# A change to a kernel

A Trainium2 kernel in Tile for eight cores. Each change is traced through the code before it is run; then its result is given, and at the end why.

## The inputs

From the reference program:

~~~python
kernel_name = 'mk_xattn_seq_d2_seqx_r2_c9be3d'
~~~

The reference program's inputs, by name, type and shape, before any split over the cores:

~~~text
x: bfloat16 [8, 100, 512]
ctx_1024: bfloat16 [8, 722, 512]
L0_xattn_wq: bfloat16 [512, 512]
L0_xattn_bq: bfloat16 [512]
L0_xattn_wk: bfloat16 [512, 512]
L0_xattn_bk: bfloat16 [512]
L0_xattn_wv: bfloat16 [512, 512]
L0_xattn_bv: bfloat16 [512]
L0_xattn_wo: bfloat16 [512, 512]
L0_xattn_bo: bfloat16 [512]
L0_xattn_ln1_g: bfloat16 [512]
L0_xattn_ln1_b: bfloat16 [512]
L0_xattn_ln2_g: bfloat16 [512]
L0_xattn_ln2_b: bfloat16 [512]
L0_xattn_w1: bfloat16 [512, 2048]
L0_xattn_b1: bfloat16 [2048]
L0_xattn_w2: bfloat16 [2048, 512]
L0_xattn_b2: bfloat16 [512]
L1_xattn_Wq: bfloat16 [512, 1024]
L1_xattn_Wk: bfloat16 [512, 1024]
L1_xattn_Wv: bfloat16 [512, 1024]
L1_xattn_Wfc: bfloat16 [1024, 512]
L1_xattn_gamma: bfloat16 [512]
L1_xattn_beta: bfloat16 [512]
~~~

## The kernel

This version passes the check below.

~~~python
from concourse import mybir
from concourse.libnrt import PhysicalAddress, get_dma_mask_from_physical, logical_to_physical_core_id
BF = mybir.dt.bfloat16
F32 = mybir.dt.float32
ACT = mybir.ActivationFunctionType
OP = mybir.AluOpType
AX = mybir.AxisListType
ENG = mybir.EngineType
SQ, SK, E = 100, 722, 512
SKP = 768
KT = 6
KN = [128] * 5 + [82]
TABLE = "natural_log_exp_and_others"
def input_shard_spec():
    b = ("core_a", "core_b", "hbm")
    return {"x": (b, None, None), "ctx_1024": (b, None, None)}
def kernel(tc, ins, outs):
    nc = tc.nc
    from contextlib import ExitStack
    from itertools import chain
    with ExitStack() as es:
        cst = es.enter_context(tc.sbuf_pool(name="cst", bufs=1))
        wk_ = es.enter_context(tc.sbuf_pool(name="work", bufs=3))
        pools = {}
        def psum(wide, narrow):
            if pools:
                pools["stack"].close()
            st = pools["stack"] = es.enter_context(ExitStack())
            pools["p1"] = st.enter_context(tc.psum_pool(name=f"p{wide}{len(names)}", bufs=wide, reuse_waits="tile"))
            pools["s"] = st.enter_context(tc.psum_pool(name=f"s{wide}{len(names)}", bufs=narrow, reuse_waits="tile"))
            names.append(wide)
        names = []
        es.enter_context(tc.manual_schedule(engines={ENG.PE, ENG.Activation, ENG.DVE, ENG.SP}))
        psum(2, 4)
        def T(shape, dt, name):
            return cst.tile(shape, dt, name=name)
        def P1T():
            return pools["p1"].tile([128, 2, 512], F32, name="p1")
        def S(shape=(128, 512), dt=F32):
            return pools["s"].tile(list(shape), dt, name="s")
        craw = T([128, KT, E], BF, "craw")
        xs = T([128, E], BF, "xs")
        ctx = ins["ctx_1024"]
        nc.sync.dma_start(out=craw[:, 0, :], in_=ctx[0, 0:128, :])
        nc.scalar.dma_start(out=craw[:, 1, :], in_=ctx[0, 128:256, :])
        nc.scalar.dma_start(out=craw[:, 2, :], in_=ctx[0, 256:384, :])
        nc.scalar.dma_start(out=craw[:, 3:5, :], in_=ctx[0, 384:640, :].rearrange("(t p) d -> p t d", p=128))
        def wtile(key, kt, n):
            return T([128, kt, n], BF, "w_" + key), ins[key][:, :].rearrange("(k p) n -> p k n", p=128)
        wk, wk_d = wtile("L0_xattn_wk", 4, 512)
        wq, wq_d = wtile("L0_xattn_wq", 4, 512)
        wv, wv_d = wtile("L0_xattn_wv", 4, 512)
        wo, wo_d = wtile("L0_xattn_wo", 4, 512)
        w1, w1_d = wtile("L0_xattn_w1", 4, 2048)
        w2, w2_d = wtile("L0_xattn_w2", 16, 512)
        Wk = [T([128, 4, 512], BF, f"Wk{i}") for i in range(2)]
        Wk_d = ins["L1_xattn_Wk"][:, :].rearrange("(k p) n -> p k n", p=128)
        Wq, Wq_d = wtile("L1_xattn_Wq", 4, 1024)
        Wv, Wv_d = wtile("L1_xattn_Wv", 4, 1024)
        Wf, Wf_d = wtile("L1_xattn_Wfc", 8, 512)
        for i in range(2):
            nc.sync.dma_start(out=Wv[:, 2 * i : 2 * i + 2, 0:512], in_=Wv_d[:, 2 * i : 2 * i + 2, 0:512])
        nc.sync.dma_start(out=craw[:82, 5, :], in_=ctx[0, 640:722, :])
        nc.sync.dma_start(out=xs[:SQ, :], in_=ins["x"][0, :, :])
        nc.sync.dma_start(out=Wk[0][:], in_=Wk_d[:, :, 0:512])
        nc.sync.dma_start(out=wk[:], in_=wk_d)
        prmA = T([8, 128], BF, "prmA")
        prmC = T([12, 128], BF, "prmC")
        prmB = T([24, 128], BF, "prmB")
        for i, nme in enumerate(["ln1_g", "ln1_b"]):
            nc.scalar.dma_start(out=prmA[4 * i : 4 * i + 4, :], in_=ins["L0_xattn_" + nme][:].rearrange("(a b) -> a b", b=128))
        nc.scalar.preload_act_table_set(TABLE)
        ident = T([128, 128], BF, "ident")
        nc.gpsimd.memset(ident[:], 0.0)
        nc.gpsimd.affine_select(
            out=ident[:], in_=ident[:], compare_op=OP.not_equal, fill=1.0, base=0, pattern=[[-1, 128]], channel_multiplier=1
        )
        ones = T([1, 128], BF, "ones")
        nc.gpsimd.memset(ones[:], 1.0)
        eps_t = {}
        for e in (1e-5, 1e-6):
            t = T([128, 1], F32, "eps%d" % len(eps_t))
            nc.gpsimd.memset(t[:], e)
            eps_t[e] = t
        mv = T([128, KT + 1, 2], F32, "mv")
        nc.gpsimd.memset(mv[:], 1.0)
        cn = T([128, KT, E], BF, "cn")
        nc.gpsimd.memset(cn[64:128, 5, :], 0.0)
        for i, nme in enumerate(["bk", "bq", "bv"]):
            nc.gpsimd.dma_start(out=prmC[4 * i : 4 * i + 4, :], in_=ins["L0_xattn_" + nme][:].rearrange("(a b) -> a b", b=128))
        def bload(key):
            t = T([128, E], BF, "b_" + key)
            nc.gpsimd.dma_start(out=t[:], in_=ins[key][:].partition_broadcast(128))
            return t
        for i, (nme, r0, nr) in enumerate([("ln2_g", 0, 4), ("ln2_b", 4, 4), ("b1", 8, 16)]):
            nc.gpsimd.dma_start(out=prmB[r0 : r0 + nr, :], in_=ins["L0_xattn_" + nme][:].rearrange("(a b) -> a b", b=128))
        K0T = T([128, 4, SKP], BF, "K0T")
        QP = 112
        Q0T = T([128, 4, QP], BF, "Q0T")
        V0 = T([128, KT, 16, 33], BF, "V0")
        K1T = T([128, 8, SKP], BF, "K1T")
        V1 = T([128, KT, 16, 65], BF, "V1")
        Q1T = T([128, 8, QP], BF, "Q1T")
        nc.gpsimd.memset(Q0T[:, :, SQ:QP], 0.0)
        nc.gpsimd.memset(Q1T[:, :, SQ:QP], 0.0)
        nc.gpsimd.memset(K1T[:, :, SK:SKP], 0.0)
        nc.gpsimd.memset(V0[:, :, :, 32:33], 1.0)
        nc.gpsimd.memset(V1[:, :, :, 64:65], 1.0)
        sel1 = T([128, 128], BF, "sel1")
        nc.gpsimd.memset(sel1[:], 0.0)
        for r in range(2):
            nc.gpsimd.memset(sel1[64 * r : 64 * r + 1, :], 1.0)
        NM = 4
        ms = []
        for i in range(NM):
            m = T([128, 128], BF, f"m{i}")
            nc.gpsimd.memset(m[:], 0.0)
            ms.append(m)
        NP = 4
        pTs = []
        for i in range(NP):
            p = T([128, 2, KT, 128], BF, f"pT{i}")
            nc.gpsimd.memset(p[:, :, :, SQ:128], 0.0)
            pTs.append(p)
        xps = []
        for i in range(3):
            t = T([QP, 2, SKP], BF, f"xp{i}")
            nc.gpsimd.memset(t[:, :, SK:SKP], 0.0)
            xps.append(t)
        def rstd_of(out, var, eps):
            nc.scalar.activation(out, var, ACT.Ln, bias=eps_t[eps][: var.shape[0], :])
            nc.scalar.activation(out, out, ACT.Exp, scale=-0.5)
        PARTS = [(0, 256), (256, 256)]
        every = [T([128, 8, w], BF, f"every{c0}") for c0, w in PARTS]
        for t in every:
            nc.gpsimd.memset(t[:SQ], 0.0)
        rows = T([1, 2, E], BF, "rows")
        nc.gpsimd.dma_start(out=rows[:, 0, :], in_=ins["L0_xattn_bo"][:].unsqueeze(0))
        b2B = bload("L0_xattn_b2")
        gaB = bload("L1_xattn_gamma")
        beB = bload("L1_xattn_beta")
        st = T([128, KT + 1, 6], F32, "st")
        rs = T([128, KT + 1, 1], F32, "rs")
        xn = T([128, E], BF, "xn")
        cT = T([128, 4, SK], BF, "cT")
        nT = craw[:].rearrange("p t e -> p (t e)").rearrange("p (d k) -> p d k", d=4)
        cnT = T([128, KT, 4, 128], BF, "cnT")
        def ln_stats(i, src, n):
            nc.vector.bn_stats(st[:n, i, :], src)
            nc.vector.bn_aggr(mv[:n, i, :], st[:n, i, :])
        def ln_apply(i, dst, src, n):
            nc.vector.tensor_scalar(dst, src, mv[:n, i, 0:1], rs[:n, i, :], OP.subtract, OP.mult)
        def raw_tr(t):
            n = KN[t]
            ps = S((128, 4, 128), BF)
            for d in range(4):
                nc.tensor.transpose(ps[:, d, :n], craw[:n, t, d * 128 : (d + 1) * 128], ident[:n, :n])
            (nc.vector.tensor_copy if t < 2 else nc.scalar.copy)(cT[:, :, t * 128 : t * 128 + n], ps[:, :, :n])
        def crossbar(t0, t1):
            nc.sync.dma_start_transpose(
                out=cnT[:, t0:t1].rearrange("p t d r -> p (t d) r"), in_=cn[:, t0:t1, :].rearrange("p t e -> p (t e)")
            )
        def affine(t0, d, act=False):
            dst = nT[:, d, t0 * 128 : t0 * 128 + 256].rearrange("p (t r) -> p t r", r=128)
            src = cnT[:, t0 : t0 + 2, d, :]
            if act:
                nc.scalar.activation(dst, src, ACT.Identity, bias=B1[:, d : d + 1], scale=G1[:, d : d + 1])
            else:
                nc.vector.tensor_scalar(dst, src, G1[:, d : d + 1], B1[:, d : d + 1], OP.mult, OP.add)
        def transp4(dst, src, scale, bias):
            ps = S((128, 4, 128), BF)
            for d in range(4):
                nc.tensor.transpose(ps[:, d, :SQ], src[:SQ, d * 128 : (d + 1) * 128], ident[:SQ, :SQ])
            for d in range(4):
                nc.vector.tensor_scalar(
                    dst[:, d, :], ps[:, d, :SQ], scale[:, d : d + 1], bias[:, d : d + 1], OP.mult, OP.add
                )
        def kproj(ps, j, w, src, hf):
            for d in range(4):
                yield nc.tensor.matmul(
                    ps, w[:, d, j * 128 : (j + 1) * 128], src[:, d, hf * 361 : hf * 361 + 361], start=d == 0, stop=d == 3
                )
        def vproj(ps, t, w, src, c0):
            for d in range(4):
                yield nc.tensor.matmul(
                    ps, src[:, d, t * 128 : t * 128 + KN[t]], w[:, d, c0 : c0 + 512], start=d == 0, stop=d == 3
                )
        def run(g):
            for _ in g:
                pass
        def k1_full(j):
            ps = P1T()
            for hf in range(2):
                run(kproj(ps[:, hf, :361], j % 4, Wk[j // 4], cT, hf))
            nc.scalar.copy(K1T[:, j, 0:SK].rearrange("p (h k) -> p h k", h=2), ps[:, :, :361])
        def bank(wide):
            if wide is None:
                return S()
            return P1T()[:, 0, :] if wide is True else wide
        onv = [False]
        def evac(dst, src):
            (nc.vector.tensor_copy if onv[0] else nc.scalar.copy)(dst, src)
        def k1_half(j, hf, wide=None):
            ps = bank(wide)
            yield from kproj(ps[:, :361], j % 4, Wk[j // 4], cT, hf)
            evac(K1T[:, j, hf * 361 : hf * 361 + 361], ps[:, :361])
        def k0_half(j, hf, wide=None):
            ps = bank(wide)
            yield from kproj(ps[:, :361], j, wk, nT, hf)
            if onv[0]:
                nc.vector.tensor_scalar(
                    K0T[:, j, hf * 361 : hf * 361 + 361], ps[:, :361], BK[:, j : j + 1], None, OP.add
                )
            else:
                nc.scalar.activation(
                    K0T[:, j, hf * 361 : hf * 361 + 361], ps[:, :361], ACT.Identity, bias=BK[:, j : j + 1]
                )
        def v1_half(t, hf, wide=None):
            n = KN[t]
            ps = bank(wide)
            yield from vproj(ps[:n, :], t, Wv, cT, hf * 512)
            evac(V1[:n, t, hf * 8 : hf * 8 + 8, 0:64], ps[:n, :].rearrange("p (h e) -> p h e", e=64))
        def v0_one(t, _, wide=None):
            n = KN[t]
            ps = bank(wide)
            yield from vproj(ps[:n, :], t, wv, nT, 0)
            evac(V0[:n, t, :, 0:32], ps[:n, :].rearrange("p (h e) -> p h e", e=32))
        def q_proj(dst, w, src, g, bias, n=4):
            ps = S((128, 4, 128), F32)
            for j in range(n):
                for d in range(4):
                    nc.tensor.matmul(
                        ps[:, j, :SQ], w[:, d, (g + j) * 128 : (g + j + 1) * 128], src[:, d, :], start=d == 0, stop=d == 3
                    )
            if bias is None:
                nc.scalar.mul(dst[:, g : g + n, :SQ], ps[:, :n, :SQ], SC1)
            else:
                nc.vector.scalar_tensor_tensor(
                    dst[:, g : g + 4, :SQ],
                    ps[:, :, :SQ],
                    SC0,
                    bias.unsqueeze(2).to_broadcast([128, 4, SQ]),
                    OP.mult,
                    OP.add,
                )
        fill = []
        def unit(wide=None):
            f, a, b = fill.pop(0)
            return f(a, b, wide)
        def filler(k=1, on=False):
            onv[0] = on
            for _ in range(k):
                if fill:
                    run(unit())
            onv[0] = False
        warm = T([128, 512], BF, "warm")
        nc.vector.memset(warm[:], 0.0)
        wps = S()
        for i in range(5):
            nc.tensor.matmul(wps[:], warm[:, 0:128], warm[:])
        ln_stats(0, craw[:, 0, :], 128)
        raw_tr(0)
        raw_tr(1)
        ln_stats(1, craw[:, 1, :], 128)
        rstd_of(rs[:, 0:2, 0], mv[:, 0:2, 1], 1e-5)
        run(v1_half(0, 0))
        raw_tr(2)
        run(v1_half(1, 0))
        ln_stats(2, craw[:, 2, :], 128)
        for t in range(2):
            ln_apply(t, cn[:, t, :], craw[:, t, :], 128)
        crossbar(0, 2)
        nc.sync.dma_start(out=wq[:], in_=wq_d)
        ln_stats(3, craw[:, 3, :], 128)
        raw_tr(3)
        rstd_of(rs[:, 2:4, 0], mv[:, 2:4, 1], 1e-5)
        raw_tr(4)
        ln_stats(4, craw[:, 4, :], 128)
        for t in range(2, 4):
            ln_apply(t, cn[:, t, :], craw[:, t, :], 128)
        crossbar(2, 4)
        nc.sync.dma_start(out=wv[:], in_=wv_d)
        run(v1_half(2, 0))
        raw_tr(5)
        ln_stats(5, craw[:82, 5, :], 82)
        rstd_of(rs[:, 4:6, 0], mv[:, 4:6, 1], 1e-5)
        run(v1_half(3, 0))
        pA_ps = S((128, 32), BF)
        nc.tensor.transpose(pA_ps[:, :8], prmA[:8, :], ident[:8, :8])
        nc.tensor.transpose(pA_ps[:, 8:20], prmC[:12, :], ident[:12, :12])
        ln_stats(6, xs[:SQ, :], SQ)
        rstd_of(rs[:, 6:7, 0], mv[:, 6:7, 1], 1e-5)
        ln_apply(4, cn[:, 4, :], craw[:, 4, :], 128)
        ln_apply(5, cn[:82, 5, :], craw[:82, 5, :], 82)
        crossbar(4, 6)
        PA = T([128, 20], F32, "PA")
        nc.vector.tensor_copy(PA[:], pA_ps[:, :20])
        G1, B1, BK, BQ, BV = [PA[:, 4 * i : 4 * i + 4] for i in range(5)]
        SC0, SC1 = 1.0 / 32**0.5, 1.0 / 8.0
        nc.sync.dma_start(out=Wk[1][:], in_=Wk_d[:, :, 512:1024])
        nc.sync.dma_start(out=Wv[:, :, 512:1024], in_=Wv_d[:, :, 512:1024])
        nc.sync.dma_start(out=wo[:], in_=wo_d)
        for i in range(4):
            nc.sync.dma_start(out=w1[:, :, 512 * i : 512 * i + 512], in_=w1_d[:, :, 512 * i : 512 * i + 512])
        ln_apply(6, xn[:SQ, :], xs[:SQ, :], SQ)
        nc.vector.tensor_scalar(BQ, BQ, SC0, None, OP.mult)
        run(v1_half(4, 0))
        run(v1_half(5, 0))
        for d in range(4):
            affine(0, d)
        k1_full(0)
        xnT = T([128, 4, SQ], BF, "xnT")
        transp4(xnT, xn, G1, B1)
        for d in range(4):
            affine(2, d)
        k1_full(1)
        for d in range(4):
            affine(4, d, d % 2)
        k1_full(2)
        psum(3, 2)
        run(k0_half(0, 0))
        run(k0_half(0, 1))
        q_proj(Q0T, wq, xnT, 0, BQ)
        run(k1_half(3, 0))
        OT0 = T([128, 4, SQ], BF, "OT0")
        neg1 = T([128, 2], F32, "neg1")
        nc.gpsimd.memset(neg1[:], -1.0)
        class Attn:
            def __init__(self, L):
                self.L = L
                self.QT, self.KT_, self.V, self.OT = (Q0T, K0T, V0, OT0) if L == 0 else (Q1T, K1T, V1, None)
                self.dh = 32 if L == 0 else 64
                self.R = 4 if L == 0 else 2
                self.sel = None if L == 0 else sel1
                self.copy = nc.scalar.copy if L else nc.vector.tensor_copy
                self.mT = {}
                self.oq = None
                self.ready = None
                self.OTs = {}
                self.done = []
                self.n = 0
            def loc(self, p, k):
                h = 2 * p + k
                return h // self.R, (h % self.R) * self.dh
            def p1(self, p, k):
                j, a = self.loc(p, k)
                m = ms[p % NM]
                tl = P1T()
                for hf in range(2):
                    yield nc.tensor.matmul(
                        tl[:SQ, hf, :361],
                        self.QT[a : a + self.dh, j, :SQ],
                        self.KT_[a : a + self.dh, j, hf * 361 : hf * 361 + 361],
                    )
                nc.vector.tensor_reduce(m[:SQ, a : a + 1], tl[:SQ, :, :361], AX.XY, OP.max, negate=True)
            def mt(self, p, ps):
                m = ms[p % NM]
                nc.tensor.transpose(ps[:, :SQ], m[:SQ, :], ident[:SQ, :SQ])
            def mt_copy(self, p, ps):
                mT = wk_.tile([128, SQ], BF, name="mT")
                self.copy(mT[:], ps[:, :SQ])
                self.mT[p] = mT
            def mtfin(self, p, upto=8, copy=None):
                ps = S((128, 3, 128), BF)
                mo = cst.tile([128, 3, SQ], BF, name=f"mo{self.n}")
                self.n += 1
                lo = hi = 1
                if p is not None:
                    nc.tensor.transpose(ps[:, 0, :SQ], ms[p % NM][:SQ, :], ident[:SQ, :SQ])
                    self.mT[p] = mo[:, 0, :]
                    lo = 0
                for j, oq in [x for x in self.done if x[0] <= upto]:
                    nc.tensor.transpose(ps[:, hi, :SQ], oq[:SQ].rearrange("p h e -> p (h e)"), ident[:SQ, :SQ])
                    self.OTs[j] = mo[:, hi, :]
                    hi += 1
                self.done = [x for x in self.done if x[0] > upto]
                (copy or self.copy)(mo[:, lo:hi, :], ps[:, lo:hi, :SQ])
            def p2(self, p, k, h, s=None):
                j, a = self.loc(p, k)
                dh = self.dh
                k0, k1 = ((0, 3, 6) if k and not self.L else (0, 2, 6))[h : h + 2]
                n = k1 - k0
                if s is None:
                    s = S()
                for i in range(n):
                    kt = k0 + i
                    yield nc.tensor.matmul(
                        s[:, i * SQ : (i + 1) * SQ],
                        self.KT_[a : a + dh, j, kt * 128 : kt * 128 + 128],
                        self.QT[a : a + dh, j, :SQ],
                        start=i == 0,
                        stop=False,
                    )
                yield nc.tensor.matmul(
                    s[:, : n * SQ],
                    self.sel[a : a + dh, :],
                    self.mT[p][a : a + dh, :].unsqueeze(1).to_broadcast([dh, n, SQ]),
                    start=False,
                    stop=True,
                )
                nc.scalar.activation(
                    pTs[p % NP][:, k, k0:k1, :SQ],
                    s[:, : n * SQ].rearrange("p (k q) -> p k q", q=SQ),
                    ACT.Exp,
                )
            def av(self, p, bank=None):
                dh = self.dh
                w = dh + 1
                if bank is None:
                    bank = S()
                o = bank[:, : 2 * w].rearrange("p (k e) -> p k e", k=2)
                ready, self.ready = self.ready, None
                if ready:
                    ft = bank[:, 256:320].bitcast(BF)
                    self.fin_tr(ready, ft)
                for k in (1, 0):
                    h = 2 * p + k
                    for kt in range(KT):
                        n = KN[kt]
                        nc.tensor.matmul(
                            o[:, k, :], pTs[p % NP][:n, k, kt, :], self.V[:n, kt, h, :], start=kt == 0, stop=kt == KT - 1
                        )
                ri = wk_.tile([128, 2], F32, name="ri")
                if self.L and p < 5:
                    os = wk_.tile([128, 2, w], F32, name="os")
                    nc.scalar.copy(os[:SQ], o[:SQ])
                    oq = T([128, 2, dh], BF, f"oqd{p}")
                    nc.gpsimd.tensor_tensor(ri[:SQ, :], os[:SQ, :, dh], neg1[:SQ, :], OP.pow)
                    nc.gpsimd.tensor_tensor(
                        oq[:SQ], os[:SQ, :, 0:dh], ri[:SQ, :].unsqueeze(2).to_broadcast([SQ, 2, dh]), OP.mult
                    )
                    self.done.append((p, oq))
                    return
                if self.L:
                    nc.vector.reciprocal(ri[:SQ, :], o[:SQ, :, dh])
                    oq = T([128, 2, dh], BF, f"oqd{p}")
                    nc.vector.tensor_tensor(
                        oq[:SQ], o[:SQ, :, 0:dh], ri[:SQ, :].unsqueeze(2).to_broadcast([SQ, 2, dh]), OP.mult
                    )
                    self.done.append((p, oq))
                    return
                nc.vector.reciprocal(ri[:SQ, :], o[:SQ, :, dh])
                if p % 2 == 0:
                    self.oq = wk_.tile([128, 4, dh], BF, name="oq0")
                c = 2 * (p % 2)
                nc.vector.tensor_tensor(
                    self.oq[:SQ, c : c + 2, :],
                    o[:SQ, :, 0:dh],
                    ri[:SQ, :].unsqueeze(2).to_broadcast([SQ, 2, dh]),
                    OP.mult,
                )
                if p % 2:
                    self.ready = (p // 2, self.oq)
                if ready:
                    self.fin_copy(ready, ft)
            def fin_tr(self, ready, ps):
                nc.tensor.transpose(ps[:, :SQ], ready[1][:SQ].rearrange("p h e -> p (h e)"), ident[:SQ, :SQ])
            def fin_copy(self, ready, ps):
                j = ready[0]
                nc.vector.tensor_scalar(self.OT[:, j, :], ps[:, :SQ], BV[:, j : j + 1], None, OP.add)
            def fin(self):
                ready, self.ready = self.ready, None
                ps = S((128, 128), BF)
                self.fin_tr(ready, ps)
                self.fin_copy(ready, ps)
        def inter(*gens):
            gens = [g for g in gens if g is not None]
            while gens:
                for g in list(gens):
                    try:
                        next(g)
                    except StopIteration:
                        gens.remove(g)
        def step(*gens, n=1):
            for _ in range(n):
                for g in gens:
                    next(g, None)
        fill += [(k0_half, 1, 0), (k0_half, 1, 1)] + [(v0_one, t, 0) for t in range(KT)]
        fill += [(k0_half, j, hf) for j in (2, 3) for hf in range(2)]
        fill += [(k1_half, 3, 1)] + [(k1_half, j, hf) for j in range(4, 8) for hf in range(2)]
        fill += [(v1_half, t, 1) for t in range(KT)]
        A = Attn(0)
        mx = [T([128, 2], F32, f"mx{i}") for i in range(4)]
        def scores(b):
            tl = [P1T(), P1T()]
            for hf in range(2):
                for k in range(2):
                    j, a = A.loc(b, k)
                    nc.tensor.matmul(
                        tl[k][:QP, hf, :361],
                        A.QT[a : a + A.dh, j, :],
                        A.KT_[a : a + A.dh, j, hf * 361 : hf * 361 + 361],
                    )
            for k in range(2):
                nc.vector.tensor_reduce(mx[b % 4][:QP, k : k + 1], tl[k][:QP, :, :361], AX.XY, OP.max, negate=True)
            return tl
        def expo(b, k, tl):
            nc.scalar.activation(
                xps[b % 3][:, k, 0:SK].rearrange("p (h c) -> p h c", h=2),
                tl[k][:QP, :, :361],
                ACT.Exp,
                bias=mx[b % 4][:QP, k : k + 1],
            )
        def transpose(b, k0, k1):
            nc.sync.dma_start_transpose(
                out=pTs[b % NP][:, k0:k1].rearrange("p h k q -> p (h k) q")[:, :, :QP],
                in_=xps[b % 3][:, k0:k1, :].rearrange("p h k -> p (h k)"),
            )
        def fin():
            if A.ready:
                A.fin()
        def w2_load(b):
            nc.sync.dma_start(out=w2[:, 2 * b : 2 * b + 2, :], in_=w2_d[:, 2 * b : 2 * b + 2, :])
        def second(b, tl):
            expo(b, 1, tl)
            transpose(b, 1, 2)
            if not A.L and b < 5:
                w2_load(b)
        prev = None
        for b in range(8):
            d = b - 3
            if b:
                filler(1)
                second(b - 1, prev)
                if d >= 0:
                    A.av(d)
                else:
                    filler(1, True)
            prev = scores(b)
            if b == 0:
                run(unit(True))
            elif b < 4:
                filler(1)
            if b == 7:
                psum(2, 4)
            expo(b, 0, prev)
            transpose(b, 0, 1)
            if b == 0:
                filler(1)
        second(7, prev)
        for b in range(5, 8):
            w2_load(b)
        nc.sync.dma_start(out=Wq[:], in_=Wq_d)
        nc.sync.dma_start(out=Wf[:], in_=Wf_d)
        A.av(5)
        filler(1)
        filler(1, True)
        filler(1)
        A.av(6)
        psx = P1T()
        psx = psx[:, 0, :]
        nc.tensor.matmul(psx[:SQ, :], ident[:SQ, :SQ], xs[:SQ, :], start=True, stop=False)
        nc.tensor.matmul(psx[:SQ, :], ones[0:1, :SQ], rows[0:1, 0, :], start=False, stop=False)
        for j in range(3):
            nc.tensor.matmul(psx[:SQ, :], OT0[:, j, :], wo[:, j, :], start=False, stop=False)
        A.av(7)
        filler(1)
        A.fin()
        filler(1)
        nc.tensor.matmul(psx[:SQ, :], OT0[:, 3, :], wo[:, 3, :], start=False, stop=True)
        PB = T([128, 24], F32, "PB")
        st2 = T([128, 6], F32, "st2")
        mv2 = T([128, 2], F32, "mv2")
        rs2 = T([128, 1], F32, "rs2")
        yn = T([128, E], BF, "yn")
        nc.vector.bn_stats(st2[:SQ, :], psx[:SQ, :])
        nc.vector.bn_aggr(mv2[:SQ, :], st2[:SQ, :])
        rstd_of(rs2[:SQ, :], mv2[:SQ, 1:2], 1e-5)
        pB_ps = S((128, 24), BF)
        nc.tensor.transpose(pB_ps[:, :24], prmB[:24, :], ident[:24, :24])
        nc.vector.tensor_copy(PB[:], pB_ps[:, :24])
        filler(2)
        G2, B2, BH = PB[:, 0:4], PB[:, 4:8], PB[:, 8:24]
        nc.vector.tensor_scalar(yn[:SQ, :], psx[:SQ, :], mv2[:SQ, 0:1], rs2[:SQ, :], OP.subtract, OP.mult)
        ynT = T([128, 4, SQ], BF, "ynT")
        nc.scalar.preload_act_table(ACT.Gelu)
        transp4(ynT, yn, G2, B2)
        filler(1)
        x1b = T([128, E], BF, "x1b")
        nc.vector.tensor_tensor(x1b[:SQ, :], psx[:SQ, :], b2B[:SQ, :], OP.add)
        hT = T([128, 16, SQ], BF, "hT")
        for g in range(4):
            ps = S((128, 4, 128))
            for j in range(4):
                i = 4 * g + j
                for d in range(4):
                    nc.tensor.matmul(
                        ps[:, j, :SQ], w1[:, d, i * 128 : (i + 1) * 128], ynT[:, d, :], start=d == 0, stop=d == 3
                    )
            for j in range(4):
                i = 4 * g + j
                nc.scalar.activation(hT[:, i, :], ps[:, j, :SQ], ACT.Gelu, bias=BH[:, i : i + 1])
        ps = [S((128, 2, 128)) for _ in range(2)]
        for d in range(4):
            nc.tensor.matmul(
                ps[d // 2][:, d % 2, :SQ], x1b[:SQ, d * 128 : (d + 1) * 128], ident[:SQ, :SQ], start=d % 2 == 0, stop=False
            )
        for i in range(16):
            for d in range(4):
                nc.tensor.matmul(
                    ps[d // 2][:, d % 2, :SQ],
                    w2[:, i, d * 128 : (d + 1) * 128],
                    hT[:, i, :],
                    start=False,
                    stop=i == 15 and d % 2 == 1,
                )
        nc.scalar.preload_act_table_set(TABLE)
        x2T = T([128, 4, SQ], BF, "x2T")
        nc.vector.tensor_copy(x2T[:, 0:2, :], ps[0][:, :, :SQ])
        nc.scalar.copy(x2T[:, 2:4, :], ps[1][:, :, :SQ])
        filler(1)
        q_proj(Q1T, Wq, x2T, 0, None, 1)
        q_proj(Q1T, Wq, x2T, 1, None, 3)
        psum(3, 2)
        ND, HOLD = 5, 7
        A = Attn(1)
        def hold(late):
            for t in every:
                nc.gpsimd.tensor_copy(t[:SQ, 0, 0:4], late[:SQ, 0:4])
        def fc(j):
            nc.tensor.matmul(psz[:SQ, :], A.OTs[j], Wf[:, j, :], start=False, stop=j == 7)
        def section(b, c, mid=None):
            pa, pb = (A.p1(b, 0), A.p1(b, 1)) if b < 8 else (iter(()), iter(()))
            if c >= 0:
                s10, s00, x, y = S(), S(), S(), S()
                s11, s01 = (x, y) if b < 9 else (y, x)
                q10, q00, q11, q01 = A.p2(c, 1, 0, s10), A.p2(c, 0, 0, s00), A.p2(c, 1, 1, s11), A.p2(c, 0, 1, s01)
            else:
                q10 = q00 = q11 = q01 = iter(())
            step(pa)
            step(q10, n=4)
            step(pa, pa)
            step(q11, n=4)
            step(q00, n=2)
            step(q11)
            step(q00, n=2)
            step(q11)
            if mid:
                mid()
            step(q01, n=4)
            step(pb)
            step(q01)
            step(pb, pb)
            return q01
        for b in range(8):
            c, d = b - 2, b - 3
            if 0 < b <= ND:
                second(b - 1, prev)
            if b < ND:
                prev = scores(b)
                if d >= 0:
                    A.av(d)
                if b == 0:
                    q_proj(Q1T, Wq, x2T, 4, None)
                    filler(1, True)
                filler(1)
                if b == ND - 1:
                    psum(2, 4)
                expo(b, 0, prev)
                transpose(b, 0, 1)
                continue
            last = section(b, c if c >= ND else -1)
            if b > ND:
                A.mtfin(b - 1, d - 2)
            step(last)
            if d >= 0:
                A.av(d)
            if b == HOLD:
                hold(A.mT[b - 1])
        step(section(8, 6, lambda: A.mtfin(7, 3, nc.vector.tensor_copy)))
        step(section(9, 7))
        pw = P1T()
        psz = P1T()
        psz = psz[:, 0, :]
        A.av(5, pw[:, 0, :])
        A.av(6)
        A.av(7)
        for d in range(4):
            nc.tensor.matmul(psz[:SQ, d * 128 : (d + 1) * 128], x2T[:, d, :], ident[:], start=d == 0, stop=False)
        fc(0)
        fc(1)
        A.mtfin(None, 5)
        fc(2)
        fc(3)
        A.mtfin(None)
        fc(4)
        fc(5)
        fc(6)
        fc(7)
        st3 = T([128, 6], F32, "st3")
        mv3 = T([128, 2], F32, "mv3")
        rs3 = T([128, 1], F32, "rs3")
        nc.vector.bn_stats(st3[:SQ, :], psz[:SQ, :])
        nc.vector.bn_aggr(mv3[:SQ, :], st3[:SQ, :])
        rstd_of(rs3[:SQ, :], mv3[:SQ, 1:2], 1e-6)
        zn = T([128, E], F32, "zn")
        mine = [T([128, w], BF, f"mine{c0}") for c0, w in PARTS]
        for (c0, w), m in zip(PARTS, mine):
            c = slice(c0, c0 + w)
            nc.vector.scalar_tensor_tensor(
                zn[:SQ, c], psz[:SQ, c], mv3[:SQ, 0:1], gaB[:SQ, c], OP.subtract, OP.mult
            )
            nc.vector.scalar_tensor_tensor(m[:SQ, :], zn[:SQ, c], rs3[:SQ, :], beB[:SQ, c], OP.mult, OP.add)
        with tc.collective(
            replica_groups=[list(range(8))], shared_outs=[t[:SQ] for t in every], sems=len(PARTS)
        ) as cc:
            recv = cc.sems
            for arm in tc.SwitchCoreId([ENG.Pool]):
                rank = arm.logical % 8
                root = logical_to_physical_core_id(arm.logical - rank, arm.node_id_4, trn_type="TRN2")
                if rank:
                    to = PhysicalAddress.from_phys(root)
                    for i, m in enumerate(mine):
                        cc.remote_dma(
                            every[i][:SQ, rank, :],
                            m[:SQ, :],
                            remote_sem=recv[i],
                            pid=to.pnc,
                            routing_id=to.rid,
                            dma_engine_mask=get_dma_mask_from_physical(arm.pa.phys, root),
                        )
                else:
                    cc.wait_entry_barrier(synchronizes=[t[:SQ] for t in every])
                    inc = 0
                    for r in range(1, 8):
                        src = logical_to_physical_core_id(arm.logical + r, arm.node_id_4, trn_type="TRN2")
                        inc += bin(get_dma_mask_from_physical(src, root)).count("1")
                    for i, t in enumerate(every):
                        cc.wait_inc(recv[i], inc, acquire=[t[:SQ]])
        out = outs[0]
        for (c0, w), m in zip(PARTS, mine):
            nc.scalar.dma_start(out=out[0, :, c0 : c0 + w], in_=m[:SQ, :])
        for (c0, w), t in zip(PARTS, every):
            nc.sync.dma_start(out=out[1:8, :, c0 : c0 + w].rearrange("r p f -> p r f"), in_=t[:SQ, 1:8, :])
~~~

## The check

Each version is built for the chip and then run in the instruction-level simulator with its race detector on. The run must end, and the outputs must be finite and agree with the reference within bounds. A version can fail by a data race, a semaphore race, a deadlock, NaN or inf, wrong values, a read of memory that it has not written, or a refusal by the build. The simulator fills memory that was never written with NaN and refuses most reads of bytes that still belong to an earlier tile. Tile gives a tile its slot at its first write; tiles of one tag take their slots in the order in which the code first writes them, while other ready work may be reordered; a deadlock over slots is found when the kernel is built. The race detector takes semaphore waits and drains, with what follows from them, as order. Queue order serves between TensorE's matmuls and transposes, except in the row-tile case below; on another engine it does not order a compute instruction's write after an earlier compute instruction's read, whatever the distance. It also counts as data races, when nothing orders them, two engines on one PSUM bank and 32-partition quadrant, reads included; two matmuls from different row tiles of one tiling mode into one bank and quadrant; and two Pool instructions in which different Q7 cores both read or both write the same 16 partitions, the cores being counted from each operand's start partition. A wait on an engine's compute instruction covers its earlier compute instructions. Most reads of SBUF or PSUM bytes last written under another tensor's name are refused, padding included.

## Change 1, to the kernel above

~~~diff
--- before.py
+++ after.py
@@ -483,9 +483,9 @@
         mx = [T([128, 2], F32, f"mx{i}") for i in range(4)]
         def scores(b):
             tl = [P1T(), P1T()]
-            for hf in range(2):
-                for k in range(2):
-                    j, a = A.loc(b, k)
+            for k in range(2):
+                j, a = A.loc(b, k)
+                for hf in range(2):
                     nc.tensor.matmul(
                         tl[k][:QP, hf, :361],
                         A.QT[a : a + A.dh, j, :],
@@ -518,24 +518,22 @@
                 w2_load(b)
         prev = None
         for b in range(8):
-            d = b - 3
             if b:
-                filler(1)
                 second(b - 1, prev)
-                if d >= 0:
-                    A.av(d)
-                else:
-                    filler(1, True)
             prev = scores(b)
+            expo(b, 0, prev)
+            transpose(b, 0, 1)
+            if b == 7:
+                psum(2, 4)
             if b == 0:
                 run(unit(True))
-            elif b < 4:
+            if b >= 3:
+                A.av(b - 3)
+            filler(1)
+            if b in (1, 2):
+                filler(1, True)
                 filler(1)
-            if b == 7:
-                psum(2, 4)
-            expo(b, 0, prev)
-            transpose(b, 0, 1)
-            if b == 0:
+            if b == 3:
                 filler(1)
         second(7, prev)
         for b in range(5, 8):
@@ -648,16 +646,16 @@
                 second(b - 1, prev)
             if b < ND:
                 prev = scores(b)
-                if d >= 0:
-                    A.av(d)
                 if b == 0:
                     q_proj(Q1T, Wq, x2T, 4, None)
                     filler(1, True)
-                filler(1)
+                expo(b, 0, prev)
+                transpose(b, 0, 1)
                 if b == ND - 1:
                     psum(2, 4)
-                expo(b, 0, prev)
-                transpose(b, 0, 1)
+                if d >= 0:
+                    A.av(d)
+                filler(1, b % 2 == 0)
                 continue
             last = section(b, c if c >= ND else -1)
             if b > ND:
~~~

### Trace

1. Hunks in order.
   - Hunk 1, `scores`: loops swapped, k outer and hf inner. Touches `tl[0]`, `tl[1]` (p1 tag, two banks each).
   - Hunk 2, L0 loop: `expo(b, 0)` and `transpose(b, 0, 1)` move directly behind `scores(b)`. `A.av(b-3)` and the fillers follow. `psum(2, 4)` at b=7 now precedes `A.av(4)` and one filler. Touches tags p1 and s, `fill`, `pTs`, `xps`.
   - Hunk 3, L1 loop: the same reordering. `psum(2, 4)` at b=4 precedes `A.av(1)`. The trailing filler evacuates on VectorE for even b.

2. Hunk 1. Each tile still receives two matmuls, `tl[k][:QP, hf, :361]`, one per bank (361 fp32 = 1444 B < 2048 B). Operands and flags are unchanged. Could two row tiles meet in one bank? For b=0, k=0 has a=0 and k=1 has a=32, but `tl[0]` and `tl[1]` are separate tiles with separate banks, and each bank gets one matmul. The earlier tenant of a bank was read by an engine before its release, so a wait lies between.

3. Does `fill` supply every producer in time? Its items are: 0-1 K0T j=1; 2-7 V0 t=0..5; 8-9 j=2; 10-11 j=3; 12 K1T (3,1); 13-20 K1T j=4..7; 21-26 V1. That is 27.
   Taken in the new L0 loop: b=0: 2 (`run(unit(True))`, filler); b=1: 3 (total 5); b=2: 3 (8); b=3: 2 (10); b=4..7: one each (14). The old loop also gives 2+3+3+2+4 = 14.

4. Readers against those totals.
   - `scores(2)` reads K0T j=1: 5 items taken, items 0-1 present.
   - `A.av(0)` at b=3 comes before that trip's fillers: 8 taken, so V0 t=0..5 (items 2-7) are just complete.
   - `scores(4)` reads j=2: 10 taken, items 8-9 just complete. The old order had 11.
   - `scores(6)` reads j=3: 12 taken, items 10-11 just complete.
   Every margin is zero, yet each write precedes its read in the code, so Tile records the dependency.

5. Between the loops the fillers take 3+2+2+1+1 = 9, total 23. L1 b=0 takes `filler(1, True)` and `filler(1, b % 2 == 0)`: 25; b=1: 26; b=2: 27. `A.av(0)` at b=3 reads V1 with all 27 done. K1T was complete at 21, before `scores(0)` of L1. At b=3 and b=4 `fill` is empty, so the filler does nothing.

6. `pTs` has 4 buffers. At b, `transpose(b, 0, 1)` overwrites `pTs[b % 4]`, last read by `A.av(b-4)`, which was issued at trip b-1. For b=4 that is `A.av(0)` from b=3; for b=7, `A.av(3)` from b=6. `xps` has 3: `expo(3, 0)` overwrites index 0, read by the transposes of b=0. `mx` has 4 and its last reader, `expo(b, 1)`, is one trip old at most. All transposes remain on `nc.sync`, one stream.

7. p1 slots under `psum(3, 2)`, L0. `scores(0)` takes tiles 0,1; `unit(True)` takes 2; trip b takes 2b+1 and 2b+2. `expo(b-1, 1)` in `second` precedes `scores(b)`, so at most two tiles are open besides the unit's. No cycle there. The unit's ACT copy is now behind `expo(0, 0)`, and `expo(0, 0)` needs only scores and the reduce. That is acyclic.

8. b=7: now a new pool's tiles are written while `tl[1]` of `scores(7)` is still to be read by `second(7, prev)`. Is this a cycle? `A.av(4)` takes an S tile, then `filler(1)` takes another and evacuates with `nc.scalar.copy`, which sits on ACT ahead of `expo(7, 1)`. If either S tile had to wait for `expo(7, 1)`, PE would wait on ACT and ACT on PE: deadlock.
   Layout taken in pool order: old p1 banks 0-5, old s 6-7; new p1 banks 0-3, new s 4-7. In rotation, `scores(7)` has tiles 15 and 16, slots 0 and 1, banks 0-3. New S banks 4-5 were slot 2, tile 14 = `scores(6)` k=1, last read by `expo(6, 1)` in `second(6, prev)` before `scores(7)`. Banks 6-7 held old S tiles whose readers are all earlier. No S tile then needs `expo(7, 1)`.

9. That result rests on slots rotating and on reuse being waited for per tile. `reuse_waits="tile"` points to the latter. If slots went by release order instead, the b=0 order 0,2,1 would lead to slots 0,2 for `scores(7)`, putting `tl[1]` on banks 4-5 and closing the cycle. The allocator's code is not printed, so this stays a risk and not a finding.

10. L1, b=4. No unit takes a wide tile here (`filler(1, True)` uses S). Trip b takes 2b, 2b+1; b=4 takes tiles 8,9: slots 2 and 0. Slot 2 (banks 4-5) is `tl[0]`, released by `expo(4, 0)`, now issued before `psum(2, 4)`. `A.av(1)` waits for that; its `nc.scalar.copy(os...)` is behind `expo(4, 0)` on ACT, so it cannot block it. `tl[1]` in slot 0 (banks 0-1) is needed only by the next p1 tile, in `section(5)`, after `second(4, prev)`. The filler is empty. It closes.

11. S pool with two buffers: `q_proj`, fillers and `A.av` each finish their reads before a third S tile is requested. The chain `ready`/`fin_copy` keeps its call order av(0)..av(7), so OT0 j=0,1,2 are written before `psx` reads them.

12. Hunk 3's VectorE evacuation: at b=0 it handles `v1_half`, a `tensor_copy` from fp32 PSUM to bf16 SBUF, legal with one PSUM input. At b=2 likewise. Bank use between engines is ordered through the tile's dependencies.

13. Weighing: no missing producer, no overwritten buffer, no illegal operand. The riskiest access is the new pool's S tile at L0 b=7 ahead of `expo(7, 1)`; it is closed by `scores(7)` landing on banks 0-3 with per-tile reuse waits. The forecast is a pass, with a slot deadlock as the leading alternative.

Verdict before the run: it passes the check (chance of passing: 70 in 100).

### Result

The version deadlocked.

~~~text
concourse.bass_interp.DeadlockException: Deadlock detected!
Core 0, ins I-688, BassTilePoolBoundary (release boundary of pool p31) from kernel.py::27 deadlocked waiting for instruction I-720, InstActivation from kernel.py::498 to complete in instruction I-688
Core 0, ins I-688, BassTilePoolBoundary (release boundary of pool p31) from kernel.py::27 deadlocked waiting for instruction I-2683, BassTileRelease from test.py::541 to start in instruction I-688
Core 0, ins I-689, BassTilePoolBoundary (alloc boundary of pool p22) from kernel.py::29 deadlocked waiting for instruction I-688, BassTilePoolBoundary (release boundary of pool p31) from kernel.py::27 to start in instruction I-689
Core 0, ins I-692, BassTilePoolBoundary (alloc boundary of pool s22) from kernel.py::30 deadlocked waiting for instruction I-688, BassTilePoolBoundary (release boundary of pool p31) from kernel.py::27 to start in instruction I-692
Core 0, ins I-696, InstMatmult from kernel.py::457 deadlocked waiting for instruction I-692, BassTilePoolBoundary (alloc boundary of pool s22) from kernel.py::30 to complete in instruction I-696
Core 0, ins I-697, InstMatmult from kernel.py::420 deadlocked waiting for instruction I-692, BassTilePoolBoundary (alloc boundary of pool s22) from kernel.py::30 to complete in instruction I-697
Core 0, ins I-697, InstMatmult from kernel.py::420 deadlocked waiting for instruction I-696, InstMatmult from kernel.py::457 to start in instruction I-697
Core 0, ins I-698, InstMatmult from kernel.py::420 deadlocked waiting for instruction I-692, BassTilePoolBoundary (alloc boundary of pool s22) from kernel.py::30 to complete in instruction I-698
Core 0, ins I-698, InstMatmult from kernels/kernel.p
~~~

## Trying a fix

Line 27 closes pool `p31`. I-688, its release boundary, waits for I-720, an `expo` activation (line 498). I-720 is numbered after the boundary, so it is `expo(7, 1)` from `second(7, prev)`. I-692, the alloc boundary of `s22`, waits for I-688. `A.av(4)`'s transpose I-696 (line 457) and matmuls I-697 and I-698 (line 420) wait for `s22`. The next filler, K1T (4,0), evacuates on ACT ahead of I-720 but needs PE behind those matmuls: a cycle. Hunk 2 moved `psum(2, 4)` ahead of both; step 8 reasoned by bank, but the boundary waits for the whole pool. No new-pool work may precede the last old reader. Hunk 3 repeats the slip: `A.av(1)`'s `os` copy precedes `expo(4, 1)` on ACT. Moving each switch behind av and filler keeps the early expo.

~~~diff
--- before.py
+++ after.py
@@ -524,6 +524,4 @@
             expo(b, 0, prev)
             transpose(b, 0, 1)
-            if b == 7:
-                psum(2, 4)
             if b == 0:
                 run(unit(True))
@@ -536,4 +534,6 @@
             if b == 3:
                 filler(1)
+            if b == 7:
+                psum(2, 4)
         second(7, prev)
         for b in range(5, 8):
@@ -652,9 +652,9 @@
                 expo(b, 0, prev)
                 transpose(b, 0, 1)
-                if b == ND - 1:
-                    psum(2, 4)
                 if d >= 0:
                     A.av(d)
                 filler(1, b % 2 == 0)
+                if b == ND - 1:
+                    psum(2, 4)
                 continue
             last = section(b, c if c >= ND else -1)
~~~

`A.av(4)`, its filler and `A.av(1)` now use the old two-slot S pool, as in the earlier trips. After each switch the next work is `second`, which issues the last old reader before any new tile is written. Filler counts stay 14, 23 and 27, and no buffer grows. A later fault hidden by the build's deadlock, such as a race in the reordered L1 loop, is the remaining risk, and it looks small. Chance of passing: 88 in 100.

The patched version passed the check.

The run confirms that the build now completes and the outputs pass; the patched version was not run on a chip. The patch cures the fault. It gives up the earlier change to four S slots: `A.av(4)`, its filler and `A.av(1)` stay in the two-slot pool. The L1 move was not tested alone. "No new-pool work may precede the last old reader" is too strict: only work that the reader's engine waits for closes a ring.

## Why change 1 failed

The rule, from the message, is that while the build orders the instructions, a new pool on closed space waits for the release of the whole old pool; `reuse_waits="tile"` does not shorten that wait.

In the passing kernel `A.av(4)` and the filler came before `psum`. Between it and `expo(7, 1)` stood only `expo(7, 0)` and one DMA transpose, neither using a new tile. L1 b=4 was protected in the same way: `A.av(1)` preceded the switch, and `expo(4, 1)` came before the next new tile.

On a chip. The build stops while the instructions are being ordered, so no program exists and nothing reaches a chip.

The trace in hindsight. Step 8 asked the right question, then closed it with "No S tile then needs `expo(7, 1)`". It assumed that the per-tile wait also governs the passage from a closed pool to a new one. `pools["stack"].close()` with `tl[1]` still to be read by `expo(7, 1)` should have been followed as one boundary over the whole pool. The old code's order, with no new tile between `psum` and `second(7, prev)`, pointed the same way.

Step 9 named the per-tile wait as an assumption but let `reuse_waits="tile"` vouch for it, and tied the deadlock risk to slot order, which does not matter here. In step 10 "It closes" is false: `nc.scalar.copy(os...)` comes after `expo(4, 0)`, but also before `expo(4, 1)`, which the closing pool needs. So `tl[1]` is not "needed only by the next p1 tile". Step 13 repeats step 8's closing. The fill totals of steps 3 to 5 recount correctly (14, 23, 27). Step 4's "Every margin is zero" is false for `scores(2)`, which needs two items and comes after five; this has no part in the failure.

To carry over. When a change moves the closing of a PSUM pool, list every read and write of the old pool's tiles still to be issued, and check that neither that access nor an earlier instruction on its engine depends, directly or through another engine, on a tile of the new pool. Where the new pool lies on the old pool's space, count the whole old pool as one wait, whatever banks or slots the new tile would get.
